# A change to a kernel

A Trainium2 kernel in raw Bass. Each change is traced through the code before it is run; then its result is given, and at the end why.

## The inputs

From the reference program:

~~~python
kernel_name = 'mk_xattn_seq_d4_seqx_r2_4c1af9'
~~~

The reference program's inputs, by name, type and shape:

~~~text
x: float32 [8, 512, 512]
ctx_2048: float32 [8, 512, 1024]
mask_S_fk1: float32 [512]
mask_S_fk0: float32 [512]
L0_xattn_Wq: float32 [512, 1024]
L0_xattn_Wk: float32 [1024, 1024]
L0_xattn_Wv: float32 [1024, 1024]
L0_xattn_Wo: float32 [1024, 512]
L0_xattn_bo: float32 [512]
L0_xattn_token_indices_A: int32 [2]
L0_xattn_token_indices_B: int32 [2]
L1_xattn_wq: float32 [512, 512]
L1_xattn_wk: float32 [1024, 128]
L1_xattn_wv: float32 [1024, 128]
L1_xattn_wo: float32 [512, 512]
L1_xattn_norm_w: float32 [512]
L2_xattn_wq: float32 [512, 512]
L2_xattn_wk: float32 [1024, 128]
L2_xattn_wv: float32 [1024, 128]
L2_xattn_wo: float32 [512, 512]
L2_xattn_norm_w: float32 [512]
L3_xattn_wq: float32 [512, 512]
L3_xattn_wk: float32 [1024, 128]
L3_xattn_wv: float32 [1024, 128]
L3_xattn_wo: float32 [512, 512]
L3_xattn_norm_w: float32 [512]
~~~

## The kernel

This version passes the check below. Parts that the changes do not touch are left out, as marked.

~~~python
from contextlib import ExitStack, contextmanager
import concourse.bass as bass
from concourse import mybir
P = 128
W = 512
F32 = mybir.dt.float32
F32R = mybir.dt.float32r
I32 = mybir.dt.int32
ALU = mybir.AluOpType
ACT = mybir.ActivationFunctionType
AX = mybir.AxisListType
B = 8
C = 512
CT = 1024
S = 512
INNER0 = 1024
INNER = 512
KV = 128
LAYERS = 3
PROJ = INNER0 + LAYERS * KV
KT = S // P
QT = S // P
CK = C // P
EPS = 1e-5
SUPPRESS = 20.0
DMA = 16
SHIFT = 96
BIAS = 64
def as_f32(ap):
    return ap.bitcast(F32)
def project_contexts(nc, ctx_t, wk, wv, k_scratch, v_scratch, first, bias, bias_rows):
# ... lines 32 to 34 left out
    KB = PROJ // P
# ... lines 36 to 41 left out
    START = [("c", 0), ("w", 0), *(("c", j) for j in range(1, NCH)), *(("w", n) for n in range(1, 5))]
    EARLY = 5
    LAST_RAW = RAW - 1
    BANKS = 4
    V_BANK = 2 * KB % BANKS
    with ExitStack() as mem:
        def sb(n, shape, dt):
            return mem.enter_context(nc.sbuf_tensor(f"{name}_{n}", shape, dt))
        def sem(n):
            return mem.enter_context(nc.semaphore(f"{name}_{n}"))
# ... lines 52 to 69 left out
        ps = mem.enter_context(nc.psum_tensor(f"{name}_ps", [P, BANKS, W], F32))
        raw_in = [sem(f"raw_in{i}") for i in range(RAW)]
        w_rounded = sem("w_rounded")
        w_split = sem("w_split")
# ... lines 74 to 110 left out
        def pairs(eng, body):
            body(0, False)
            with eng.Fori(1, PAIRS - 1) as bb:
                body(bb, False)
            body(PAIRS - 1, True)
# ... lines 116 to 119 left out
        block = mem.enter_context(nc.Block())
        @block.gpsimd
        def _(pool):
            for credit in (*k_stored, *v_stored):
                pool.sem_inc(credit, 1)
            pool.iota(key_i[:, :], pattern=[[1, PER]], base=0, channel_multiplier=PER).then_inc(key_made, 1)
# ... lines 126 to 359 left out
        self.T = inner // P
        self.H = P // head
        self.shared = shared_kv
        self.PASS = 4 * head // P
        self.NS = self.H // 2 * KT
        self.M = self.H * QT
        self.KHEADS = 1 if shared_kv else self.H
        assert self.M == 2 * self.NS and self.T % RING == 0
RING = 4
AHEAD = 3
def attention_layers(nc, name, kind, x_in, x_out, k_scratch, v_scratch, wq, wo, shared, norm_w=None,
                     bias=None):
    L, d, T, H, NS, M, PASS = kind.layers, kind.d, kind.T, kind.H, kind.NS, kind.M, kind.PASS
    N = L * B
    has_norm = norm_w is not None
    scale = d ** -0.5
    UT = T // RING
    PRE = (KT - 1, KT - 1) if has_norm else (KT,)
    SUMS = sum(PRE) - len(PRE)
    WO_AT = (1, 3)
    PARTS = 4
    SPLIT_AT = T - AHEAD
    LEAD = M + (12 if has_norm else 2)
    PLACES = (10, 10, M, M, 12) if has_norm else (M,) * T + (0,)
    FIRST = [sum(PLACES[:t]) for t in range(T + 1)]
# ... lines 385 to 388 left out
    SQ = CK
    MS = 1 + PARTS
    EARLIER = 1 if has_norm else 0
    LOAD_AT = 2 if has_norm else T - 4
    RS = 4 if kind.shared else 2
    RES = 4 if kind.shared else 2
    UR = CK // RES
    with ExitStack() as mem:
        def sb(n, shape, dt):
            return mem.enter_context(nc.sbuf_tensor(f"{name}_{n}", shape, dt))
        def sem(n):
            return mem.enter_context(nc.semaphore(f"{name}_{n}"))
        wq_hi, wq_lo = (w[:, :, 0:T * P] for w in shared["wq"])
        wo_hi = sb("wo_hi", [P, T, C], F32R)
        wo_lo = sb("wo_lo", [P, T, C], F32R)
        x_hi, x_lo = shared["x"]
        x_raw = shared["x_raw"]
        x_res = sb("x_res", [P, RS, S], F32)
        qn_hi = sb("qn_hi", [P, S], F32R)
        qn_lo = sb("qn_lo", [P, S], F32R)
        a_hi = sb("a_hi", [P, T, S], F32R)
        a_lo = sb("a_lo", [P, T, S], F32R)
        q_ops = sb("q_ops", [P, RING, H, PASS, S], F32R)
        k_ops = sb("k_ops", [P, RING, kind.KHEADS, PASS, S], F32R)
        v = sb("v", [P, KT, P], F32)
        probs = sb("probs", [P, NS, 2, S], F32)
        sums = sb("sums", [P, H // 2, 2, S], F32)
        stage = sb("stage", [P, 2, S], F32)
        results = sb("results", [P, RES, S], F32) if has_norm else stage
        max_cols = sb("max_cols", [P, 2, P + QT], F32)
        ident = sb("ident", [P, P], F32)
        ones = sb("ones", [P, P if has_norm else d], F32)
        if has_norm:
            w_raw = sb("w_raw", [P, 1, 4 * W], F32)
            qf = sb("qf", [P, S], F32)
            inv = sb("inv", [P, S], F32)
            sq = sb("sq", [P, CK, S], F32)
            ms = sb("ms", [P, 2, S], F32)
            nw = sb("nw", [P, CK], F32)
# ... lines 428 to 430 left out
            out_raw = sb("out_raw", [P, S], F32)
        ps = mem.enter_context(nc.psum_tensor(f"{name}_ps", [P, 8, W], F32))
        OUTB, DENB = 6, 3
        TURNB, QB = 2, 5
# ... lines 435 to 440 left out
        SUMB = OUTB
        OB = (0, 1, 3, 2)
        consts = sem("consts")
        consts_v = sem("consts_v")
        rows_in = sem("rows_in")
        rows_set = sem("rows_set")
        w_in = [sem(f"w_in{i}") for i in range(2)]
        nw_in = sem("nw_in")
        w_rounded = sem("w_rounded")
        w_split = sem("w_split")
        x_in_s = sem("x_in")
        x_hi_done = sem("x_hi_done")
        x_split = sem("x_split")
        sq_step = sem("sq_step")
        ssum_done = sem("ssum_done")
        ms_step = sem("ms_step")
        inv_done = sem("inv_done")
        q_proj = sem("q_proj")
        q_taken = sem("q_taken")
        q_hi = sem("q_hi")
        q_lo = sem("q_lo")
        q_in = [sem(f"q_in{i}") for i in range(RING)]
        k_in = [sem(f"k_in{i}") for i in range(RING)]
        v_in = sem("v_in")
        smax = sem("smax")
        reduced = sem("reduced")
        turned = sem("turned")
        shifted = sem("shifted")
        scored = sem("scored")
        exped = sem("exped")
        pv = sem("pv")
        summed = sem("summed")
        den_done = sem("den_done")
        den_taken = sem("den_taken")
        recip_done = sem("recip_done")
        normed = sem("normed")
        out_taken = sem("out_taken")
        o_hi = sem("o_hi")
        o_lo = sem("o_lo")
        o_proj = sem("o_proj")
        res_in = [sem(f"res_in{i}") for i in range(RS)]
        added = sem("added")
        stored = [sem(f"stored{i}") for i in range(RES)]
        def bank(i):
            return ps[:, i, :]
        def q_bank(t, early):
            return bank((QB, TURNB, OUTB)[t] if early else QB)
# ... lines 488 to 511 left out
        block = mem.enter_context(nc.Block())
# ... lines 513 to 542 left out
            def load_x(b):
                src = x_in[b].rearrange("(k p) s -> p k s", p=P)
                sp.dma_start(x_raw[:, :, :], src).then_inc(x_in_s, DMA)
# ... lines 546 to 668 left out
            def sum_squares(n):
                for k in range(1, CK):
                    pool.wait_ge(sq_step, n * SQ + k)
                    pool.tensor_tensor(sq[:, 0, :], sq[:, 0, :], sq[:, k, :], ALU.add).then_inc(sq_step, 1)
# ... lines 673 to 681 left out
            def rest_q(it, t):
                if has_norm:
                    pool.wait_ge(q_hi, it * T + t + 1)
                    pool.tensor_tensor(qn_lo[:, :], qf[:, :], as_f32(qn_hi[:, :]), ALU.subtract).then_inc(q_lo, 1)
            def rest_output(it, t):
                pool.wait_ge(o_hi, it * T + t + 1)
                pool.tensor_tensor(a_lo[:, t, :], stage[:, t % 2, :], as_f32(a_hi[:, t, :]), ALU.subtract)\
                    .then_inc(o_lo, 1)
            for t in range(AHEAD):
                rest_q(0, t)
            def normalise(it, t):
                pool.wait_ge(recip_done, (it * T + t + 1) * PARTS)
                pool.wait_ge(out_taken, 1 + it * T + t + 1)
                pool.tensor_tensor(stage[:, t % 2, :], out_raw[:, :], stage[:, t % 2, :], ALU.mult).then_inc(normed, 1)
# ... lines 696 to 730 left out
            def round_x(n, c):
                act.wait_ge(x_in_s, (n + 1) * DMA)
                act.activation(x_hi[:, c * XT:(c + 1) * XT, :], x_raw[:, c * XT:(c + 1) * XT, :], ACT.Copy).then_inc(x_hi_done, 1)
            def squares(n):
                act.wait_ge(x_in_s, (n + 1) * DMA)
                act.activation(sq[:, :, :], x_raw[:, :, :], ACT.Square).then_inc(sq_step, 1)
            def inv_rms(n):
                act.wait_ge(ms_step, MS * (n + 1))
                act.activation(inv[:, :], ms[:, 1, :], ACT.Sqrt, scale=scale * scale).then_inc(inv_done, 1)
# ... lines 740 to 751 left out
            def shift(it, t):
                act.wait_ge(turned, it * T + t + 1)
                for h in range(H):
                    ins = act.activation(q_ops[SHIFT:SHIFT + 1, t % RING, h, PASS - 1, :],
                                         ps[32 * h:32 * h + 1, TURNB, :], ACT.Copy)
                ins.then_inc(shifted, 1)
# ... lines 758 to 764 left out
            def take_outputs(it, t):
                act.wait_ge(pv, 1 + (it * T + t + 1) * KT)
                act.wait_ge(normed, 1 + it * T + t)
                act.activation(out_raw[:, :], bank(OUTB), ACT.Copy).then_inc(out_taken, 1)
            def round_output(it, t):
                act.wait_ge(normed, 1 + it * T + t + 1)
                act.activation(a_hi[:, t, :], stage[:, t % 2, :], ACT.Copy).then_inc(o_hi, 1)
# ... lines 772 to 839 left out
            def mean_square(n):
                dve.wait_ge(ssum_done, n + 1)
                dve.tensor_scalar(ms[:, 0, :], bank(SUMB), 1.0 / C, EPS, ALU.mult, ALU.add).then_inc(ms_step, 1)
            def invert_mean_square(n, i):
                w = S // PARTS
                if i == 0:
                    dve.wait_ge(ms_step, MS * n + 1)
                dve.reciprocal(ms[:, 1, i * w:(i + 1) * w], ms[:, 0, i * w:(i + 1) * w]).then_inc(ms_step, 1)
# ... lines 848 to 858 left out
            def reduce_max(it, p):
                it_m, t, n = max_place(it, p)
                dve.wait_ge(smax, max_count(it, p))
                col = n % QT + 32 * (n // QT)
                dve.tensor_reduce(max_cols[:, t % 2, col:col + 1], bank(max_bank(p)),
                                  AX.X, ALU.max, negate=True).then_inc(reduced, 1)
            def split_x(n, c):
                dve.wait_ge(x_hi_done, n * XC + c + 1)
                dve.tensor_tensor(x_lo[:, c * XT:(c + 1) * XT, :], x_raw[:, c * XT:(c + 1) * XT, :],
                                  as_f32(x_hi[:, c * XT:(c + 1) * XT, :]), ALU.subtract).then_inc(x_split, 1)
# ... lines 869 to 876 left out
            def normalise(it, t):
                dve.wait_ge(recip_done, (it * T + t + 1) * PARTS)
                dve.tensor_tensor(stage[:, t % 2, :], bank(OUTB), stage[:, t % 2, :], ALU.mult).then_inc(normed, 1)
# ... lines 880 to 968 left out
        def _(pe):
            bank_q = q_taken if has_norm else q_lo
            def sum_squares(n, parts=1):
                pe.wait_ge(sq_step, (n + 1) * SQ)
                for k in range(parts):
                    last = pe.matmul(bank(SUMB), ones[:, :], sq[:, k, :], start=(k == 0), stop=(k == parts - 1))
                last.then_inc(ssum_done, 1)
# ... lines 976 to 999 left out
            def turn(it, t):
                pe.wait_ge(reduced, (it * T + t + 1) * M)
                for q in range(QT):
                    last = pe.transpose(ps[:, TURNB, q * P:(q + 1) * P], max_cols[:, t % 2, q:q + P], ident[:, :])
                last.then_inc(turned, 1)
            def scores(it, t, n):
                s, kt, hp = t % RING, n // (H // 2), n % (H // 2)
# ... lines 1007 to 1014 left out
                for j in range(2):
                    h = 2 * hp + j
                    for p in range(PASS):
                        last = pe.matmul(bank(2 * (n % 2) + j), k_ops[:, s, k_head(h), p, kt * P:(kt + 1) * P],
                                         q_ops[:, s, h, p, :], start=(p == 0), stop=(p == PASS - 1))
                last.then_inc(scored, 1)
            def outputs(it, t, kt):
# ... lines 1022 to 1028 left out
                pe.wait_ge(exped, (it * T + t) * NS + (kt + 1) * (H // 2))
                for h in range(H):
                    c0 = (t if kind.shared else h) * d
                    last = pe.matmul(ps[h * d:(h + 1) * d, OUTB, :], v[:, kt, c0:c0 + d],
                                     probs[:, kt * (H // 2) + h // 2, h % 2, :],
                                     start=(kt == 0), stop=(kt == KT - 1), skip_group_check=True)
                last.then_inc(pv, 1)
            def denominators(it, t):
                late = range(PRE[0], KT)
                for kt in late:
                    for h in range(H):
                        pe.matmul(ps[h * d:(h + 1) * d, DENB, :], ones[:, 0:d],
                                  probs[:, kt * (H // 2) + h // 2, h % 2, :], start=(kt == late[0]), stop=False,
                                  skip_group_check=True)
                pe.wait_ge(summed, (it * T + t + 1) * SUMS)
                for h in range(H):
                    last = pe.matmul(ps[h * d:(h + 1) * d, DENB, :], ones[:, 0:d], sums[:, h // 2, h % 2, :],
                                     start=(len(late) == 0), stop=True, skip_group_check=True)
                last.then_inc(den_done, 1)
            def project_out(it, o, tiles):
                if OB[o] == TURNB and 0 in tiles:
                    pe.wait_ge(shifted, (it + 1) * T + 1)
                if OB[o] == DENB and 0 in tiles and not has_norm:
                    pe.wait_ge(den_taken, 1 + (it + 1) * T)
                for t in tiles:
                    for i, (w, a) in enumerate(((wo_hi, a_hi), (wo_hi, a_lo), (wo_lo, a_hi))):
                        last = pe.matmul(bank(OB[o]), w[:, t, o * P:(o + 1) * P], a[:, t, :],
                                         start=(t == 0 and i == 0), stop=(t == T - 1 and i == 2))
                if T - 1 in tiles:
                    last.then_inc(o_proj, 1)
            if has_norm:
                pe.wait_ge(consts, 2)
                pe.wait_ge(consts_v, 4)
                sum_squares(0, CK)
                pe.wait_ge(w_split, 1)
            for t in range(AHEAD):
                if has_norm and t == AHEAD - 1:
                    pe.wait_ge(ms_step, 1)
                project_q(0, t, first=(t == 0), early=True)
            if not has_norm:
                pe.wait_ge(consts, 4)
                pe.wait_ge(consts_v, 3)
                pe.wait_ge(rows_set, 3 * DMA)
            pe.wait_ge(bank_q, AHEAD)
# ... lines 1073 to 1076 left out
            def free_q(it, t):
                p = FIRST[t + 1] - (2 if not has_norm or t == 0 else 0)
                pe.wait_ge(reduced, max_count(it, last_use(QB, p)))
            def light_tile(it, t):
                p, half = FIRST[t], 4 + t
# ... lines 1082 to 1088 left out
                if t == 0:
                    pe.wait_ge(ms_step, MS * (it + 1) + 1)
# ... lines 1091 to 1162 left out
            with pe.Fori(0, N) as it:
                if has_norm:
# ... lines 1165 to 1169 left out
                    pe.wait_ge(w_split, WCH * (it // B + 1))
                    pe.wait_ge(o_lo, (it + 1) * T - 1)
# ... lines 1172 to 1181 left out
                    pe.wait_ge(o_lo, (it + 1) * T)
# ... lines 1183 to 1186 left out
                    for o in range(2, CK):
                        project_out(it, o, [0])
                        maxima(it, p + 3 * o)
                        project_out(it, o, [1])
                        maxima(it, p + 3 * o + 1)
                        project_out(it, o, [2])
                        maxima(it, p + 3 * o + 2)
                        project_out(it, o, [3])
                else:
                    for t in range(T):
                        head_tile(it, t)
                    pe.wait_ge(w_split, HALF)
                    pe.wait_ge(o_lo, (it + 1) * T - 2)
                    for o in range(CK - 1):
                        project_out(it, o, range(T - 2))
                    pe.wait_ge(o_lo, (it + 1) * T)
# ... lines 1203 to 1208 stand in the diff
    v_scratch = nc.dram_tensor("v_scratch", (B, KT, P, PROJ), F32, kind="Internal").ap()
    bias = dict(bo=a["bo"], rows=bias_rows, mask_a=a["mask_a"], mask_b=a["mask_b"], tok_a=a["tok_a"], tok_b=a["tok_b"])
    with ExitStack() as mem:
        def halves(n, shape):
            return [mem.enter_context(nc.sbuf_tensor(f"{n}_{part}", shape, F32R)) for part in ("hi", "lo")]
        shared = dict(wq=halves("wq", [P, CK, INNER0]), x=halves("x", [P, CK, S]))
        x_rows = a["x_t"][0].rearrange("(k p) s -> p k s", p=P)
        wq_rows = a["wq0"][0].rearrange("(k p) n -> p k n", p=P)
        first = [(x_rows[:, 2 * i:2 * i + 2, :], *(x[:, 2 * i:2 * i + 2, :] for x in shared["x"])) for i in range(2)]
        first += [(wq_rows[:, k:k + 1, :], *(w[:, k:k + 1, :] for w in shared["wq"])) for k in range(CK)]
        project_contexts(nc, a["ctx_t"], a["wk"], a["wv"], k_scratch, v_scratch, first, bias, bias["rows"])
# ... lines 1220 to 1227 stand in the diff
    from concourse.bass_utils import run_bass_kernel_spmd
    own = range(1, LAYERS + 1)
    arrays = {
        "x_t": inputs["x"].transpose(0, 2, 1),
        "ctx_t": inputs["ctx_2048"].transpose(0, 2, 1),
        "wk": np.concatenate([inputs["L0_xattn_Wk"]] + [inputs[f"L{i}_xattn_wk"] for i in own], axis=1),
        "wv": np.concatenate([inputs["L0_xattn_Wv"]] + [inputs[f"L{i}_xattn_wv"] for i in own], axis=1),
        "wq0": inputs["L0_xattn_Wq"][None],
        "wo0": inputs["L0_xattn_Wo"][None],
        "wq": np.stack([inputs[f"L{i}_xattn_wq"] for i in own]),
        "wo": np.stack([inputs[f"L{i}_xattn_wo"] for i in own]),
        "norm_w": np.stack([inputs[f"L{i}_xattn_norm_w"].reshape(CK, P).T for i in own]),
        "bo": inputs["L0_xattn_bo"].reshape(CK, P).T,
# ... lines 1241 to 1253 left out
~~~

## The check

Each version is built for the chip and then run in the instruction-level simulator with its race detector on. The run must end, and the outputs must be finite and agree with the reference within bounds. A version can fail by a data race, a semaphore race, a deadlock, NaN or inf, wrong values, a read of memory that it has not written, or a refusal by the build. The simulator fills memory that was never written with NaN and refuses most reads of bytes that still belong to an earlier tile. The race detector takes semaphore waits and drains, with what follows from them, as order. Queue order serves between TensorE's matmuls and transposes, except in the row-tile case below; on another engine it does not order a compute instruction's write after an earlier compute instruction's read, whatever the distance. It also counts as data races, when nothing orders them, two engines on one PSUM bank and 32-partition quadrant, reads included; two matmuls from different row tiles of one tiling mode into one bank and quadrant; and two Pool instructions in which different Q7 cores both read or both write the same 16 partitions, the cores being counted from each operand's start partition. A wait on an engine's compute instruction covers its earlier compute instructions. Most reads of SBUF or PSUM bytes last written under another tensor's name are refused, padding included.

## Change 1, to the kernel above

~~~diff
--- before.py
+++ after.py
@@ -1203,6 +1203,675 @@
                     for o in range(CK - 1):
                         project_out(it, o, range(T - 2, T))
                     project_out(it, CK - 1, range(T))
+def grouped_layers(nc, name, x_out, k_scratch, v_scratch, wq, wo, shared, norm_w):
+    L, d, T, H, NS, M = LAYERS, 32, INNER // P, 4, 8, 16
+    N, G = L * B, L * B * T
+    scale = d ** -0.5
+    LATE = KT - 1
+    SUMS = (LATE - 1) * (H // 2)
+    PARTS = 4
+    SQ, MS = CK, 1 + PARTS
+    LEAD = M + 6
+    LAG = T + 1
+    OUTB, FB, TURNB = 6, 7, 5
+    FIRST_QB = (FB, 0, 2)
+    FIRST_TURNB = 3
+    MAXB = (4, 5, 4, 5, 4, 5, 4, 5, 4, 5, 4, 5, 4, 4, 4, 5)
+    with ExitStack() as mem:
+        def sb(n, shape, dt):
+            return mem.enter_context(nc.sbuf_tensor(f"{name}_{n}", shape, dt))
+        def sem(n):
+            return mem.enter_context(nc.semaphore(f"{name}_{n}"))
+        wq_hi, wq_lo = (w[:, :, 0:T * P] for w in shared["wq"])
+        x_hi, x_lo = shared["x"]
+        x_raw = shared["x_raw"]
+        wo_hi, wo_lo = (w[:, :, T * P:T * P + C] for w in shared["wq"])
+        w_raw = sb("w_raw", [P, CK, T * P], F32)
+        nw = sb("nw", [P, CK], F32)
+        sq = sb("sq", [P, CK, S], F32)
+        ms = sb("ms", [P, 2, S], F32)
+        inv = sb("inv", [P, S], F32)
+        qf = sb("qf", [P, S], F32)
+        qn_hi = sb("qn_hi", [P, S], F32R)
+        qn_lo = sb("qn_lo", [P, S], F32R)
+        q_ops = sb("q_ops", [P, RING, H, S], F32R)
+        k_ops = sb("k_ops", [P, RING, S], F32R)
+        v = sb("v", [P, 2, KT, P], F32)
+        probs = sb("probs", [P, NS, 2, S], F32)
+        sums = sb("sums", [P, H // 2, 2, S], F32)
+        out_raw = sb("out_raw", [P, S], F32)
+        stage = sb("stage", [P, 2, S], F32)
+        a_hi = sb("a_hi", [P, 2, T, S], F32R)
+        a_lo = sb("a_lo", [P, 2, T, S], F32R)
+        x_res = sb("x_res", [P, 2, S], F32)
+        results = sb("results", [P, 2, S], F32)
+        max_cols = sb("max_cols", [P, 2, P + QT], F32)
+        ident = sb("ident", [P, P], F32)
+        ones = sb("ones", [P, P], F32)
+        ps = mem.enter_context(nc.psum_tensor(f"{name}_ps", [P, 8, W], F32))
+        consts = sem("consts")
+        consts_v = sem("consts_v")
+        w_in = sem("w_in")
+        nw_in = sem("nw_in")
+        w_rounded = sem("w_rounded")
+        w_split = sem("w_split")
+        x_in = sem("x_in")
+        x_rounded = sem("x_rounded")
+        x_split = sem("x_split")
+        sq_step = sem("sq_step")
+        ssum_done = sem("ssum_done")
+        ms_step = sem("ms_step")
+        inv_done = sem("inv_done")
+        q_proj = sem("q_proj")
+        q_taken = sem("q_taken")
+        q_hi = sem("q_hi")
+        q_lo = sem("q_lo")
+        q_in = [sem(f"q_in{i}") for i in range(RING)]
+        k_in = [sem(f"k_in{i}") for i in range(RING)]
+        v_in = sem("v_in")
+        smax = sem("smax")
+        reduced = sem("reduced")
+        turned = sem("turned")
+        shifted = sem("shifted")
+        scored = sem("scored")
+        exped = sem("exped")
+        pv = sem("pv")
+        summed = sem("summed")
+        den_done = sem("den_done")
+        den_taken = sem("den_taken")
+        out_taken = sem("out_taken")
+        recip_done = sem("recip_done")
+        normed = sem("normed")
+        o_hi = sem("o_hi")
+        o_lo = sem("o_lo")
+        o_proj = sem("o_proj")
+        res_in = [sem(f"res_in{i}") for i in range(2)]
+        added = sem("added")
+        stored = [sem(f"stored{i}") for i in range(2)]
+        def bank(i):
+            return ps[:, i, :]
+        def at(it, t):
+            return it + t // T, t % T
+        def tile_no(it, t):
+            return it * T + t
+        def there(it, t):
+            return not isinstance(it, int) or 0 <= it * T + t < G
+        def q_bank(it, t):
+            return bank(FIRST_QB[t] if isinstance(it, int) and it == 0 and t < AHEAD else FB)
+        def turn_bank(it, t):
+            return FIRST_TURNB if isinstance(it, int) and it == 0 and t == 0 else TURNB
+        def max_target(it, t, i):
+            return t + (LEAD + i) // M, (LEAD + i) % M
+        def out_block(it, t):
+            return it * T + t - LAG, it + (t - LAG) // T, (t - LAG) % T
+        def ring_uses(it):
+            return it + 1
+        def wait(engine, semaphore, value):
+            if not isinstance(value, int) or value > 0:
+                engine.wait_ge(semaphore, value)
+        def pairs(engine, batch):
+            for it in range(2):
+                batch(it, it)
+            with engine.Fori(1, N // 2 - 1) as j:
+                batch(2 * j, 0)
+                batch(2 * j + 1, 1)
+            for it in range(2):
+                batch(N - 2 + it, it)
+        def where(engine, it, par, r, work):
+            if isinstance(it, int):
+                if it % B == r:
+                    work()
+            elif par == r % 2:
+                with engine.If(it % B == r):
+                    work()
+        block = mem.enter_context(nc.Block())
+        @block.sync
+        def _(sp):
+            def load_k(it, t):
+                s = t % RING
+                for i, part in enumerate((0, 1, 0)):
+                    sp.dma_start(as_f32(k_ops[i * d:(i + 1) * d, s, :]),
+                                 k_scratch[it % B, INNER0 // P + it // B, part][t * d:(t + 1) * d, :])\
+                        .then_inc(k_in[s], DMA)
+            def load_q(it, t):
+                s = t % RING
+                sp.wait_ge(q_lo, tile_no(it, t) + 1)
+                for h in range(H):
+                    for i, part in enumerate((qn_lo, qn_hi, qn_hi)):
+                        sp.dma_start(as_f32(q_ops[i * d:(i + 1) * d, s, h, :]),
+                                     as_f32(part[h * d:(h + 1) * d, :])).then_inc(q_in[s], DMA)
+            def load_v(n, par):
+                src = v_scratch[n % B].rearrange("k p n -> p k n")
+                sp.dma_start(v[:, par, :, :], src[:, :, bass.ds(INNER0 + n // B * KV, KV)]).then_inc(v_in, DMA)
+            def load_x(n):
+                sp.dma_start(x_raw[:, :, :], x_out[n % B].rearrange("(k p) s -> p k s", p=P)).then_inc(x_in, DMA)
+            def load_wq(l):
+                sp.dma_start(w_raw[:, :, :], wq[l].rearrange("(k p) n -> p k n", p=P)).then_inc(w_in, DMA)
+                sp.dma_start(nw[:, :], norm_w[l]).then_inc(nw_in, DMA)
+            def load_wo(l):
+                sp.dma_start(w_raw[:, :, :], wo[l].rearrange("(k p) n -> p k n", p=P)).then_inc(w_in, DMA)
+            def load_residual(it, t):
+                n, b, o = out_block(it, t)
+                wait(sp, added, n - 1)
+                sp.dma_start(x_res[:, (t + 1) % 2, :], x_out[b % B][o * P:(o + 1) * P, :])\
+                    .then_inc(res_in[(t + 1) % 2], DMA)
+            def store(it, t):
+                n, b, o = out_block(it, t)
+                sp.wait_ge(added, n + 1)
+                sp.dma_start(x_out[b % B][o * P:(o + 1) * P, :], results[:, (t + 1) % 2, :])\
+                    .then_inc(stored[(t + 1) % 2], DMA)
+            def batch(it, par):
+                def next_wq():
+                    sp.wait_ge(w_split, 2 * ((it + 2) // B))
+                    load_wq((it + 2) // B)
+                def this_wo():
+                    sp.wait_ge(w_split, 2 * (it // B) + 1)
+                    load_wo(it // B)
+                for t in range(T):
+                    if there(it, t + AHEAD):
+                        wait(sp, scored, tile_no(it, t) * NS)
+                        load_k(*at(it, t + AHEAD))
+                    if there(it, t - LAG):
+                        load_residual(it, t)
+                    if there(it, t - LAG - 1):
+                        store(it, t - 1)
+                    if t == 1 and there(it, 2 * T):
+                        sp.wait_ge(x_split, (it + 2) * CK)
+                        load_x(it + 2)
+                    if t == 1 and there(it, T):
+                        wait(sp, pv, it * T * KT)
+                        load_v(it + 1, 1 - par)
+                    if t == 2:
+                        where(sp, it, par, 0, this_wo)
+                    if t == 3 and there(it, 2 * T):
+                        where(sp, it, par, B - 2, next_wq)
+                    if there(it, t + AHEAD):
+                        load_q(*at(it, t + AHEAD))
+                    if isinstance(it, int) and it == N - 1 and t == 0:
+                        sp.wait_ge(x_split, N * CK)
+                        load_x(N - 1)
+            load_wq(0)
+            for t in range(AHEAD):
+                load_k(0, t)
+            load_v(0, 0)
+            sp.wait_ge(sq_step, SQ)
+            load_x(1)
+            for t in range(AHEAD):
+                load_q(0, t)
+            pairs(sp, batch)
+            load_residual(N, 0)
+            store(N - 1, T - 1)
+            store(N, 0)
+            for o in range(CK):
+                sp.wait_ge(added, G - CK + o + 1)
+                sp.dma_start(x_out[B - 1][o * P:(o + 1) * P, :], sq[:, o, :]).then_inc(stored[0], DMA)
+            sp.wait_ge(stored[0], ((G - CK) // 2 + CK) * DMA)
+            sp.wait_ge(stored[1], (G - CK) // 2 * DMA)
+        @block.gpsimd
+        def _(pool):
+            pool.sem_inc(x_in, DMA)
+            pool.sem_inc(x_rounded, 2)
+            pool.sem_inc(x_split, CK)
+            pool.sem_inc(sq_step, SQ - 1)
+            pool.memset(ident[:, :], 0.0).then_inc(consts, 1)
+            pool.wait_ge(consts, 1)
+            pool.affine_select(out=ident[:, :], in_=ident[:, :], compare_op=ALU.not_equal, fill=1.0, base=0,
+                               pattern=[[-1, P]], channel_multiplier=1).then_inc(consts, 1)
+            def sum_squares(n):
+                for k in range(1, CK):
+                    pool.wait_ge(sq_step, n * SQ + k)
+                    pool.tensor_tensor(sq[:, 0, :], sq[:, 0, :], sq[:, k, :], ALU.add).then_inc(sq_step, 1)
+            def sum_probs(it, t, n):
+                g, hp = tile_no(it, t), n % (H // 2)
+                if n >= H:
+                    pool.wait_ge(summed, g * SUMS + n - H + 1)
+                pool.wait_ge(exped, g * NS + n + 1)
+                pool.tensor_tensor(sums[:, hp], (probs if n < H else sums)[:, hp], probs[:, n], ALU.add)\
+                    .then_inc(summed, 1)
+            def rest_q(it, t):
+                pool.wait_ge(q_hi, tile_no(it, t) + 1)
+                pool.tensor_tensor(qn_lo[:, :], qf[:, :], as_f32(qn_hi[:, :]), ALU.subtract).then_inc(q_lo, 1)
+            def normalise(it, t):
+                g = tile_no(it, t)
+                pool.wait_ge(recip_done, (g + 1) * PARTS)
+                pool.wait_ge(out_taken, g + 1)
+                pool.tensor_tensor(stage[:, t % 2, :], out_raw[:, :], stage[:, t % 2, :], ALU.mult).then_inc(normed, 1)
+            def rest_output(it, t, par):
+                pool.wait_ge(o_hi, tile_no(it, t) + 1)
+                pool.tensor_tensor(a_lo[:, par, t, :], stage[:, t % 2, :], as_f32(a_hi[:, par, t, :]), ALU.subtract)\
+                    .then_inc(o_lo, 1)
+            def batch(it, par):
+                for t in range(T):
+                    if there(it, t - 2):
+                        rest_output(*at(it, t - 2), par if t >= 2 else 1 - par)
+                    if isinstance(it, int) and it == 0 and t == 0:
+                        sum_squares(1)
+                    if t == T - 1 and there(it, 2 * T):
+                        sum_squares(it + 2)
+                    sum_probs(it, t, 2)
+                    sum_probs(it, t, 3)
+                    if there(it, t + AHEAD):
+                        rest_q(*at(it, t + AHEAD))
+                    sum_probs(it, t, 4)
+                    sum_probs(it, t, 5)
+                    if there(it, t - 1):
+                        normalise(*at(it, t - 1))
+            for t in range(AHEAD):
+                rest_q(0, t)
+            pairs(pool, batch)
+            rest_output(N - 1, T - 2, 1)
+            normalise(N - 1, T - 1)
+            rest_output(N - 1, T - 1, 1)
+        @block.scalar
+        def _(act):
+            def round_wq(l):
+                act.wait_ge(w_in, (2 * l + 1) * DMA)
+                act.wait_ge(nw_in, (l + 1) * DMA)
+                for k in range(CK):
+                    last = act.activation(wq_hi[:, k, :], w_raw[:, k, :], ACT.Copy, scale=nw[:, k:k + 1])
+                last.then_inc(w_rounded, 1)
+            def round_wo(l):
+                act.wait_ge(w_in, (2 * l + 2) * DMA)
+                for k in range(T):
+                    last = act.activation(wo_hi[:, k, :], w_raw[:, k, :], ACT.Copy)
+                last.then_inc(w_rounded, 1)
+            def round_x(n, i):
+                act.wait_ge(x_in, (n + 1) * DMA)
+                act.activation(x_hi[:, 2 * i:2 * i + 2, :], x_raw[:, 2 * i:2 * i + 2, :], ACT.Copy)\
+                    .then_inc(x_rounded, 1)
+            def squares(n):
+                act.wait_ge(x_in, (n + 1) * DMA)
+                act.activation(sq[:, :, :], x_raw[:, :, :], ACT.Square).then_inc(sq_step, 1)
+            def inv_rms(n):
+                act.wait_ge(ms_step, MS * (n + 1))
+                act.activation(inv[:, :], ms[:, 1, :], ACT.Sqrt, scale=scale * scale).then_inc(inv_done, 1)
+            def round_q(it, t):
+                g = tile_no(it, t)
+                act.wait_ge(q_taken, g + 1)
+                it_p, t_p = at(it, t - 1)
+                if there(it_p, t_p):
+                    act.wait_ge(q_in[t_p % RING], ring_uses(it_p) * (3 * H * DMA))
+                act.activation(qn_hi[:, :], qf[:, :], ACT.Copy).then_inc(q_hi, 1)
+            def shift(it, t, half):
+                act.wait_ge(turned, tile_no(it, t) + 1)
+                for h in range(2 * half, 2 * half + 2):
+                    last = act.activation(q_ops[SHIFT:SHIFT + 1, t % RING, h, :],
+                                          ps[32 * h:32 * h + 1, turn_bank(it, t), :], ACT.Copy)
+                last.then_inc(shifted, 1)
+            def exponential(it, t, n):
+                g = tile_no(it, t)
+                act.wait_ge(scored, g * NS + n + 1)
+                if n < 2:
+                    wait(act, summed, (g - 1) * SUMS + n + 1)
+                act.activation(probs[:, n], ps[:, 2 * (n % 2):2 * (n % 2) + 2, :], ACT.Exp).then_inc(exped, 1)
+            def take_outputs(it, t):
+                g = tile_no(it, t)
+                act.wait_ge(pv, (g + 1) * KT)
+                wait(act, normed, g)
+                act.activation(out_raw[:, :], bank(OUTB), ACT.Copy).then_inc(out_taken, 1)
+            def take_denominators(it, t):
+                g = tile_no(it, t)
+                act.wait_ge(den_done, g + 1)
+                wait(act, o_lo, g - 1)
+                act.activation(stage[:, t % 2, :], bank(FB), ACT.Copy).then_inc(den_taken, 1)
+            def round_output(it, t, par):
+                act.wait_ge(normed, tile_no(it, t) + 1)
+                act.activation(a_hi[:, par, t, :], stage[:, t % 2, :], ACT.Copy).then_inc(o_hi, 1)
+            def batch(it, par):
+                for t in range(T):
+                    exponential(it, t, 0)
+                    if there(it, t - 2):
+                        round_output(*at(it, t - 2), par if t >= 2 else 1 - par)
+                    if there(it, t - 1):
+                        take_outputs(*at(it, t - 1))
+                        take_denominators(*at(it, t - 1))
+                    exponential(it, t, 1)
+                    if isinstance(it, int) and it == 0 and t == 0:
+                        squares(1)
+                    if t == 1 and there(it, T):
+                        act.wait_ge(q_taken, (it + 1) * T)
+                        inv_rms(it + 1)
+                    exponential(it, t, 2)
+                    exponential(it, t, 3)
+                    if there(it, t + AHEAD):
+                        round_q(*at(it, t + AHEAD))
+                    if t == 1:
+                        where(act, it, par, 1, lambda: round_wo(it // B))
+                    exponential(it, t, 4)
+                    if t == 0 and there(it, T):
+                        round_x(it + 1, 0)
+                    if t == 2 and there(it, 2 * T):
+                        squares(it + 2)
+                    exponential(it, t, 5)
+                    if t == 0 and there(it, T):
+                        round_x(it + 1, 1)
+                        where(act, it, par, B - 1, lambda: round_wq(it // B + 1))
+                    exponential(it, t, 6)
+                    if there(it, t + 1):
+                        shift(*at(it, t + 1), 0)
+                    exponential(it, t, 7)
+                    if there(it, t + 1):
+                        shift(*at(it, t + 1), 1)
+            squares(0)
+            round_wq(0)
+            inv_rms(0)
+            for t in range(AHEAD):
+                round_q(0, t)
+            shift(0, 0, 0)
+            shift(0, 0, 1)
+            pairs(act, batch)
+            round_output(N - 1, T - 2, 1)
+            take_outputs(N - 1, T - 1)
+            take_denominators(N - 1, T - 1)
+            round_output(N - 1, T - 1, 1)
+        @block.vector
+        def _(dve):
+            dve.memset(max_cols[:, :, :], 0.0).then_inc(consts_v, 1)
+            dve.memset(ones[:, :], 1.0).then_inc(consts_v, 1)
+            dve.memset(as_f32(q_ops[SHIFT:P, :, :, :]), 0.0).then_inc(consts_v, 1)
+            dve.memset(as_f32(k_ops[SHIFT:P, :, :]), 1.0).then_inc(consts_v, 1)
+            def rest_wq(l):
+                dve.wait_ge(w_rounded, 2 * l + 1)
+                for k in range(CK):
+                    last = dve.scalar_tensor_tensor(out=wq_lo[:, k, :], in0=w_raw[:, k, :], scalar=nw[:, k:k + 1],
+                                                    in1=as_f32(wq_hi[:, k, :]), op0=ALU.mult, op1=ALU.subtract)
+                last.then_inc(w_split, 1)
+            def rest_wo(l):
+                dve.wait_ge(w_rounded, 2 * l + 2)
+                for k in range(T):
+                    last = dve.tensor_tensor(wo_lo[:, k, :], w_raw[:, k, :], as_f32(wo_hi[:, k, :]), ALU.subtract)
+                last.then_inc(w_split, 1)
+            def mean_square(n, from_bank):
+                dve.wait_ge(ssum_done, n + 1)
+                dve.tensor_scalar(ms[:, 0, :], bank(from_bank), 1.0 / C, EPS, ALU.mult, ALU.add).then_inc(ms_step, 1)
+            def invert_mean_square(n, i):
+                w = S // PARTS
+                if i == 0:
+                    dve.wait_ge(ms_step, MS * n + 1)
+                dve.reciprocal(ms[:, 1, i * w:(i + 1) * w], ms[:, 0, i * w:(i + 1) * w]).then_inc(ms_step, 1)
+            def take_q(it, t):
+                g = tile_no(it, t)
+                dve.wait_ge(q_proj, g + 1)
+                wait(dve, q_lo, g)
+                dve.wait_ge(inv_done, it + 1)
+                dve.tensor_tensor(qf[:, :], q_bank(it, t), inv[:, :], ALU.mult).then_inc(q_taken, 1)
+            def reduce_max(no, t, n, b):
+                dve.wait_ge(smax, no + 1)
+                col = n % QT + 32 * (n // QT)
+                dve.tensor_reduce(max_cols[:, t % 2, col:col + 1], bank(b), AX.X, ALU.max, negate=True)\
+                    .then_inc(reduced, 1)
+            def maximum(it, t, i):
+                t_m, n = max_target(it, t, i)
+                if there(it, t_m):
+                    reduce_max(tile_no(it, t) * M + LEAD + i, t_m, n, MAXB[i])
+            def split_x(n, k):
+                dve.wait_ge(x_rounded, 2 * n + k // 2 + 1)
+                dve.tensor_tensor(x_lo[:, k, :], x_raw[:, k, :], as_f32(x_hi[:, k, :]), ALU.subtract)\
+                    .then_inc(x_split, 1)
+            def reciprocal(it, t, i):
+                if there(it, t):
+                    n = S // PARTS
+                    if i == 0:
+                        dve.wait_ge(den_taken, tile_no(it, t) + 1)
+                    part = stage[:, t % 2, i * n:(i + 1) * n]
+                    dve.reciprocal(part, part).then_inc(recip_done, 1)
+            def add_result(it, t):
+                n, b, o = out_block(it, t)
+                i = (t + 1) % 2
+                uses = it * (T // 2) + (t - LAG) // 2
+                dve.wait_ge(o_proj, n + 1)
+                dve.wait_ge(res_in[i], (uses + 1) * DMA)
+                wait(dve, stored[i], uses * DMA)
+                dve.tensor_tensor(results[:, i, :], bank(FB if there(it, t) else 0), x_res[:, i, :], ALU.add)\
+                    .then_inc(added, 1)
+            def batch(it, par):
+                first = isinstance(it, int) and it == 0
+                for t in range(T):
+                    maximum(it, t, 0)
+                    if t == 0 and not first:
+                        invert_mean_square(it + 1, 2) if there(it, T) else None
+                    if t == 1 and there(it, T):
+                        split_x(it + 1, 3)
+                    maximum(it, t, 1)
+                    if t == 0 and not first and there(it, T):
+                        invert_mean_square(it + 1, 3)
+                    maximum(it, t, 2)
+                    reciprocal(*at(it, t - 1), 0)
+                    maximum(it, t, 3)
+                    maximum(it, t, 4)
+                    reciprocal(*at(it, t - 1), 1)
+                    if t == 1:
+                        where(dve, it, par, 1, lambda: rest_wo(it // B))
+                    maximum(it, t, 5)
+                    if there(it, t + AHEAD):
+                        take_q(*at(it, t + AHEAD))
+                    maximum(it, t, 6)
+                    if t == 0 and first:
+                        mean_square(1, FB)
+                    if t == T - 1 and there(it, 2 * T):
+                        mean_square(it + 2, FB)
+                    maximum(it, t, 7)
+                    maximum(it, t, 8)
+                    reciprocal(*at(it, t - 1), 2)
+                    maximum(it, t, 9)
+                    maximum(it, t, 10)
+                    reciprocal(*at(it, t - 1), 3)
+                    maximum(it, t, 11)
+                    if t == 0 and first:
+                        for i in range(PARTS):
+                            invert_mean_square(1, i)
+                    if t == 0 and there(it, T):
+                        split_x(it + 1, 0)
+                    maximum(it, t, 12)
+                    if t == T - 1 and there(it, 2 * T):
+                        invert_mean_square(it + 2, 0)
+                    if t == 0 and there(it, T):
+                        split_x(it + 1, 1)
+                    maximum(it, t, 13)
+                    if t == T - 1 and there(it, 2 * T):
+                        invert_mean_square(it + 2, 1)
+                    if t == 0 and there(it, T):
+                        split_x(it + 1, 2)
+                        where(dve, it, par, B - 1, lambda: rest_wq(it // B + 1))
+                    maximum(it, t, 14)
+                    if there(it, t - LAG):
+                        add_result(it, t)
+                    maximum(it, t, 15)
+            rest_wq(0)
+            mean_square(0, OUTB)
+            for i in range(PARTS):
+                invert_mean_square(0, i)
+            for t in range(AHEAD):
+                take_q(0, t)
+            for no in range(LEAD):
+                reduce_max(no, no // M, no % M, 4 + no % 2)
+            pairs(dve, batch)
+            for i in range(PARTS):
+                reciprocal(N - 1, T - 1, i)
+            add_result(N, 0)
+            dve.wait_ge(x_in, (N + 1) * DMA)
+            for o in range(CK):
+                dve.wait_ge(o_proj, G - CK + o + 1)
+                dve.tensor_tensor(sq[:, o, :], bank(1 + o), x_raw[:, o, :], ALU.add).then_inc(added, 1)
+        @block.tensor
+        def _(pe):
+            def sum_squares(n, b, parts=1):
+                pe.wait_ge(sq_step, (n + 1) * SQ)
+                for k in range(parts):
+                    last = pe.matmul(bank(b), ones[:, :], sq[:, k, :], start=(k == 0), stop=(k == parts - 1))
+                last.then_inc(ssum_done, 1)
+            def project_q(it, t, tiles=range(CK)):
+                if not there(it, t):
+                    return
+                if 0 in tiles:
+                    wait(pe, den_taken, tile_no(it, t) - AHEAD)
+                if 0 in tiles and t == 0:
+                    pe.wait_ge(w_split, 2 * (it // B) + 1)
+                for k in tiles:
+                    if t == 0:
+                        pe.wait_ge(x_split, it * CK + k + 1)
+                    for i, (w, x) in enumerate(((wq_hi, x_hi), (wq_hi, x_lo), (wq_lo, x_hi))):
+                        last = pe.matmul(q_bank(it, t), w[:, k, t * P:(t + 1) * P], x[:, k, :],
+                                         start=(k == 0 and i == 0), stop=(k == CK - 1 and i == 2))
+                if CK - 1 in tiles:
+                    last.then_inc(q_proj, 1)
+            def one_maximum(it, t, n, b):
+                s, h, q = t % RING, n // QT, n % QT
+                if n == 0:
+                    pe.wait_ge(k_in[s], ring_uses(it) * (3 * DMA))
+                    pe.wait_ge(q_in[s], ring_uses(it) * (3 * H * DMA))
+                pe.matmul(bank(b), q_ops[0:SHIFT, s, h, q * P:(q + 1) * P], k_ops[0:SHIFT, s, :],
+                          start=True, stop=True).then_inc(smax, 1)
+            def maximum(it, t, i):
+                t_m, n = max_target(it, t, i)
+                if there(it, t_m):
+                    no = tile_no(it, t) * M + LEAD + i
+                    if i == 15:
+                        pe.wait_ge(shifted, 2 * (tile_no(it, t) + 2))
+                    else:
+                        pe.wait_ge(reduced, no if i in (13, 14) else no - 1)
+                    one_maximum(*at(it, t_m), n, MAXB[i])
+            def turn(it, t):
+                if not there(it, t):
+                    return
+                g = tile_no(it, t)
+                if isinstance(it, int) and g >= G - 1:
+                    pe.wait_ge(reduced, G * M)
+                else:
+                    pe.wait_ge(reduced, (g - 1) * M + LEAD + 12)
+                for q in range(QT):
+                    last = pe.transpose(ps[:, TURNB, q * P:(q + 1) * P], max_cols[:, t % 2, q:q + P], ident[:, :])
+                last.then_inc(turned, 1)
+            def scores(it, t, n):
+                g, s, kt, hp = tile_no(it, t), t % RING, n // (H // 2), n % (H // 2)
+                if n < 2:
+                    pe.wait_ge(shifted, 2 * g + 1 + n)
+                wait(pe, exped, g * NS + n - 1)
+                for j in range(2):
+                    last = pe.matmul(bank(2 * (n % 2) + j), k_ops[:, s, kt * P:(kt + 1) * P], q_ops[:, s, 2 * hp + j, :],
+                                     start=True, stop=True)
+                last.then_inc(scored, 1)
+            def outputs(it, t, kt, par):
+                if not there(it, t):
+                    return
+                g = tile_no(it, t)
+                if kt == 0:
+                    if t == 0:
+                        pe.wait_ge(v_in, (it + 1) * DMA)
+                    wait(pe, out_taken, g)
+                pe.wait_ge(exped, g * NS + (kt + 1) * (H // 2))
+                for h in range(H):
+                    last = pe.matmul(ps[h * d:(h + 1) * d, OUTB, :], v[:, par, kt, t * d:(t + 1) * d],
+                                     probs[:, kt * (H // 2) + h // 2, h % 2, :],
+                                     start=(kt == 0), stop=(kt == KT - 1), skip_group_check=True)
+                last.then_inc(pv, 1)
+            def denominators(it, t):
+                if not there(it, t):
+                    return
+                g = tile_no(it, t)
+                wait(pe, added, g - LAG + 1)
+                for h in range(H):
+                    pe.matmul(ps[h * d:(h + 1) * d, FB, :], ones[:, 0:d],
+                              probs[:, LATE * (H // 2) + h // 2, h % 2, :], start=True, stop=False,
+                              skip_group_check=True)
+                pe.wait_ge(summed, (g + 1) * SUMS)
+                for h in range(H):
+                    last = pe.matmul(ps[h * d:(h + 1) * d, FB, :], ones[:, 0:d], sums[:, h // 2, h % 2, :],
+                                     start=False, stop=True, skip_group_check=True)
+                last.then_inc(den_done, 1)
+            def out_part(o, par, tiles, b):
+                for t in tiles:
+                    for i, (w, a) in enumerate(((wo_hi, a_hi), (wo_hi, a_lo), (wo_lo, a_hi))):
+                        last = pe.matmul(bank(b), w[:, t, o * P:(o + 1) * P], a[:, par, t, :],
+                                         start=(t == 0 and i == 0), stop=(t == T - 1 and i == 2))
+                if T - 1 in tiles:
+                    last.then_inc(o_proj, 1)
+            def project_out(it, t, par, tile):
+                if not there(it, t - LAG):
+                    return
+                n, b, o = out_block(it, t)
+                if tile == 0:
+                    wait(pe, den_taken, tile_no(it, t))
+                    if there(it, t + AHEAD):
+                        pe.wait_ge(q_taken, tile_no(it, t) + AHEAD + 1)
+                    if t == T - 1 and there(it, 2 * T):
+                        pe.wait_ge(ms_step, MS * (it + 2) + 1)
+                    if o == 0:
+                        pe.wait_ge(w_split, 2 * (b // B) + 2)
+                        pe.wait_ge(o_lo, (b + 1) * T)
+                out_part(o, par if t == 0 else 1 - par, [tile], FB)
+            def batch(it, par):
+                for t in range(T):
+                    scores(it, t, 0)
+                    maximum(it, t, 0)
+                    outputs(*at(it, t - 1), KT - 1, par if t > 0 else 1 - par)
+                    denominators(*at(it, t - 1))
+                    maximum(it, t, 1)
+                    scores(it, t, 1)
+                    maximum(it, t, 2)
+                    maximum(it, t, 3)
+                    project_q(*at(it, t + AHEAD), range(2))
+                    scores(it, t, 2)
+                    maximum(it, t, 4)
+                    project_q(*at(it, t + AHEAD), range(2, 3))
+                    maximum(it, t, 5)
+                    project_q(*at(it, t + AHEAD), range(3, 4))
+                    scores(it, t, 3)
+                    maximum(it, t, 6)
+                    outputs(it, t, 0, par)
+                    if isinstance(it, int) and it == 0 and t == 0:
+                        pe.wait_ge(q_taken, AHEAD + 1)
+                        sum_squares(1, FB)
+                    if t == T - 1 and there(it, 2 * T):
+                        pe.wait_ge(q_taken, tile_no(it, t) + AHEAD + 1)
+                        sum_squares(it + 2, FB)
+                    maximum(it, t, 7)
+                    scores(it, t, 4)
+                    maximum(it, t, 8)
+                    project_out(it, t, par, 0)
+                    maximum(it, t, 9)
+                    project_out(it, t, par, 1)
+                    scores(it, t, 5)
+                    maximum(it, t, 10)
+                    outputs(it, t, 1, par)
+                    maximum(it, t, 11)
+                    scores(it, t, 6)
+                    maximum(it, t, 12)
+                    project_out(it, t, par, 2)
+                    turn(*at(it, t + 1))
+                    maximum(it, t, 13)
+                    scores(it, t, 7)
+                    maximum(it, t, 14)
+                    outputs(it, t, 2, par)
+                    project_out(it, t, par, 3)
+                    maximum(it, t, 15)
+            pe.wait_ge(consts, 2)
+            pe.wait_ge(consts_v, 4)
+            sum_squares(0, OUTB, CK)
+            for t in range(AHEAD):
+                project_q(0, t)
+            for no in range(LEAD):
+                wait(pe, reduced, no - 1)
+                one_maximum(0, no // M, no % M, 4 + no % 2)
+                if no == M + 1:
+                    pe.wait_ge(reduced, M)
+                    for q in range(QT):
+                        last = pe.transpose(ps[:, FIRST_TURNB, q * P:(q + 1) * P], max_cols[:, 0, q:q + P], ident[:, :])
+                    last.then_inc(turned, 1)
+            pe.wait_ge(q_taken, AHEAD)
+            pairs(pe, batch)
+            outputs(N - 1, T - 1, KT - 1, 1)
+            denominators(N - 1, T - 1)
+            pe.wait_ge(exped, G * NS)
+            out_part(T - 1, 0, range(T), 0)
+            for o in range(CK):
+                out_part(o, 1, range(2), 1 + o)
+            pe.wait_ge(o_lo, G - 1)
+            for o in range(CK):
+                out_part(o, 1, [2], 1 + o)
+            pe.wait_ge(o_lo, G)
+            for o in range(CK):
+                out_part(o, 1, [3], 1 + o)
 def build(nc, a, out):
     k_scratch = nc.dram_tensor("k_scratch", (B, PROJ // P, 2, P, S), F32, kind="Internal").ap()
     bias_rows = nc.dram_tensor("bias_rows", (6, S), F32, kind="Internal").ap()
@@ -1220,8 +1889,7 @@
         shared["x_raw"] = mem.enter_context(nc.sbuf_tensor("x_raw", [P, CK, S], F32))
         attention_layers(nc, "a0", Kind(1, INNER0, 64, False), a["x_t"], out, k_scratch, v_scratch,
                          a["wq0"], a["wo0"], shared, bias=bias)
-        attention_layers(nc, "a1", Kind(LAYERS, INNER, 32, True), out, out, k_scratch, v_scratch,
-                         a["wq"], a["wo"], shared, norm_w=a["norm_w"])
+        grouped_layers(nc, "a1", out, k_scratch, v_scratch, a["wq"], a["wo"], shared, a["norm_w"])
 def kernel(**inputs):
     import numpy as np
     import concourse.bacc as bacc
~~~

### Trace

1. Hunk 1 adds `grouped_layers`: LAYERS=3, N=24 batches, T=4, G=96 tiles, NS=8, M=16, LEAD=22, LAG=5, SUMS=4. It has its own SBUF tensors, about 45 semaphores and one 8-bank PSUM tensor: banks 0-3 hold scores, 4/5 maxima and turn (TURNB 5), 6 OUTB, 7 FB (shared by q projection, denominators, sum of squares and output projection). `wo` now lives in the upper half of `shared["wq"]`. Hunk 2 calls it in place of the second `attention_layers`.

2. SBUF space per partition. Shared: wq halves 2×4×1024×4=32 KiB, x halves 2×8=16 KiB, x_raw 8 KiB, total 56. Local: w_raw 8, nw 16 B, sq 8, ms 4, inv 2, qf 2, qn 4, q_ops 4×4×2=32, k_ops 8, v 2×4×128×4=4, probs 8×2×2=32, sums 8, out_raw 2, stage 4, a_hi 16, a_lo 16, x_res 4, results 4, max_cols 2×132×4=1056 B, ident 0.5, ones 0.5. Sum 159+1.05, about 160 KiB. With 56 this is 216 KiB. Itemised: 8+8+4+2+2+4=28; +32=60; +8=68; +4=72; +32=104; +8=112; +2=114; +4=118; +32=150; +8=158; +1=159; plus 1056+16=1072 B. Total 56+159=215 KiB + 1072 B = 216.05 KiB.

3. Limit: the Trainium skill gives 224 KiB active and about 208 KiB usable after a 16 KiB descriptor scratch. 216.05 exceeds 208. Does the passing code show which limit applies? The old second call, has_norm, T=4, d=32, H=4, PASS=4·32/128=1, NS=2·4=8, KHEADS=1: wo_hi 4×512×4=8, wo_lo 8, x_res 4 slots=8, qn 4, a 8+8=16, q_ops 32, k_ops 8, v 2, probs 32, sums 8, stage 4, results 4 slots=8, max_cols 1, ident 0.5, ones 0.5, w_raw 8, qf 2, inv 2, sq 8, ms 4, nw. Sum: 16+8+4+16+32+8+2+32+8+4+8=138; +1+1=140; +8+2+2+8+4=164 KiB plus about 48 B. With 56 that is 220 KiB + 48 B. The passing code already uses over 220 KiB, so the limit in this build is not 208 and 216.05 fits. The count closes by the passing program's own larger sum.

4. Initial increments. `x_in` +16 and x_split +4, x_rounded +2 from pool stand for batch 0, done by `project_contexts` or the first layer; sq_step +3 stands for pool's three additions, which batch 0 skips. Who writes x_raw, x_hi, wq for batch 0? In layers, x for batch 0 is the output of a0, in `x_out[0]`; `has_norm` waits of the old code on `x_in_s` for n=0 and left-out lines decide whether a0's tail leaves x_raw, x_hi, x_lo, sq. New code: `squares(0)` waits `x_in >= 16`, met by the pool increment, and squares x_raw; `sum_squares(0, OUTB, CK)` uses all four blocks directly and SQ-1 credits plus one give 4. The old code has the same `sum_squares(0, CK)` with wait SQ=4, hence the old pool gave the same three credits. The handoff is the old design's; the lines are left out.

5. Pool credits and semaphore order: `sq_step` gets 3 early and then act's +1. `sum_squares(1)` in pool waits 4+1=5: squares(1) on act gives 5, k=1 adds 6, k=2 waits 6, 7, k=3 waits 7, 8. PE waits 8. Counts close. Batch 1's squares overwrite sq: act has no explicit wait on ssum_done(0), yet its place after `exponential(0,0,1)` follows scored, which follows PE's earlier sum_squares(0) on the same engine. Later, squares(it+2) at t=2: PE's sum_squares(it+1) ran at batch it-1, t=3; scored waits cover it.

6. First wq: `load_wq(0)` on sp writes w_raw; act waits w_in 16 and nw_in 16. wq_hi in place of a0's wq needs all a0 users finished; the Block end separates them. `load_wo(0)` at it=0, t=2 waits w_split ≥1 (rest_wq(0)). round_wo(0) runs at it%8==1, t=1, waits w_in 32. rest_wo then w_split 2. `load_wq(1)` at it=6, t=3: waits w_split 2·(8//8)=2. round_wq(1) at it=7, t=0, waits w_in 48. It overwrites wq_hi[.., 0:512] while PE's project_q for batch 7 may still read: at it=7, t=0 PE projects (7,3) ahead. In act order: round_q(7,3) occurs earlier in t=0, after exponential 3; it waits q_taken, which follows q_proj(7,3), the last read. round_wq stands after exponential(5). Closed. rest_wq writes wq_lo after w_rounded, itself after round_q. Closed.

7. wo overwritten by round_wo(l) at it=8l+1, t=1, on act after `round_q(it,t+3)`, before exponential 4. Who still reads wo_hi of layer l-1? Output of batch b is projected LAG=5 tiles later: batch 8l-1, blocks o=0..3 at tiles 4·8l+1 to 4·8l+4, that is (8l, 1..3) and (8l+1, 0). Last block at it=8l+1, t=0. Act at t=1 after exponential(3) has scored of tile t=1, following PE's project_out at t=0 in PE order. Closed. rest_wo follows. New use starts o=0 for b=8l at (8l+1, t=1) waiting w_split 2·l+2. PE at t=1 project_out tile 0 comes after scores 4, while round_wo comes before exponential 4: act needs exped 3 done, w_in. DVE rest_wo sits after maximum 4 in t=1. PE needs rest_wo before maximum 9; DVE reaches it with maxima up to 4 only. No cycle.

8. `where` with Python `it` runs eagerly; with Fori uses `engine.If(it % B == r)` with par filter. r=0 even, B-2=6 even, 1 and 7 odd. Middle js 1..10 cover it 2..21; `Fori(1, N//2-1)` is 1..10. Tail 22, 23. it=22: 22%8=6, next_wq is guarded by there(22, 3+... `there(it, 2*T)`): 22·4+8=96, not <96, skipped. it=23, B-1: guarded by there(it,T) 96, skipped. Correct. Symbolic `there` returns True; it=21: 21·4+8=92, plus t: `there(it, t+LAG)` not used; t+AHEAD ≤ 87+3 fine.

9. stored/res slot counts. Blocks n = tile-5, slot (t+1)%2 with n parity: tile 5 is t=1, slot 0, n=0. uses=it·2+(t-5)//2: tile 5: 2+(-4//2)=0 ✓; tile 6 (1,2): 2+(-3//2)=-2 →0, slot 1 ✓; tile 7: 1; tile 8 (2,0): 4+(-5//2=-3)=1 slot 1 ✓. Waits match. `load_residual` waits added n-1: x_res slot last read by block n-2, whose add makes added n-1 ✓. Final: (N,0) is tile 96, n=91, slot 1, uses 48-3=45 ✓. Stores: blocks 0..91, 46 each; total stored[0] (92//2+4)·16 ✓.

10. Residual and store order through DRAM: layer l+1 batch b loads x_out[b], stored in the tiles of the two batches after layer l's batch b. Does a wait hold the load after the store's completion? `load_x(n)` waits only x_split on sp. Stored waits are on dve `stored[i]>=uses·16` and reach sp through added. load_x(8) is issued at it=6,t=1; x_out[0]'s blocks were stored by tile 9; dve's wait for those uses by tile 11, and x_split(7), made at it=6, follows it. x_split wait value (6+2)·4=32 is batch 7's, so the chain closes. load_x(N-1) again at it=23,t=0 reads stored data of layer 1, closed alike; x_split 96.

11. x_raw overwritten by load_x(it+2) at it,t=1 after x_split(it+2)·4: batch it+1 split. squares(it+1) read x_raw earlier on act: at it-1, t=2, before round_x(it+1). x_rounded follows by act completion. Closed. For n=1: load_x(1) waits sq_step 4; does DVE use x_raw of batch 0? x_split credits stand. Closed.
x_hi overwritten by round_x(it+1) at it,t=0 after round_q(it,3). Closed, x_lo via x_rounded.

12. FB bank in one tile: denominators(t-1) waits added; take_denominators; project_q waits den_taken ≥ g-3 where g=tile+3, i.e. tile: covers tile-1 ✓; take_q; sum_squares waits q_taken ✓; project_out waits ms_step or q_taken ✓; add_result; next denominators waits added (tile-1+... g-LAG+1 with g=tile-1: tile-5, block tile-1-5 has n=tile-6, count tile-5 ✓). At tile 0, sum_squares(1) then project_q of tile 4 next waits den_taken(0); DVE mean_square(1) must precede denominators(0) writing FB at tile 1: added wait is non-positive. DVE's mean_square(1) follows maximum 6 of tile 0; PE at tile 0 maximum 9 waits reduced no-1=22+9-1, covering maximum 7 issued after mean_square. Closed. At the last tiles: without q_taken, tile 93+: den_taken suffices.
For t=3 tile, last sum_squares in it=21. Tile 95 with no project_q: project_out waits den_taken 95 ✓.

13. Maxima banks 4/5: MAXB[11]=5, 12,13,14=4, 15=5, next 0=4. turn uses 5 after maximum 12: waits reduced (g-1)·16+22+12, tile g-1 =current, i.e. maxima 0..11 reduced ✓ bank 5 free; also max_cols of g: maxima of tile g complete at index (g+1)·16 = current·16+32, ≤ +34 ✓. Max 13 (bank 4) waits no, so 12 reduced ✓; 15 waits shifted 2·(tile+2): both halves of tile+1 ✓, but act shift half 1 stands after exponential 7, which needs PE scores 7, before maximum 15 ✓. Next maximum 0, bank 4, waits no-1: previous 14 ✓. Maximum 12 waits no-1, so 10 reduced in bank 4 ✓. Maximum 1, bank 5, waits 15 ✓.
Last tiles: tile 94: (LEAD+i)//16 gives t+1 for i<10, t+2 at i≥10; tile 95 beyond, skipped, maxima total 96·16: tile 94 i=0..9 give 1504+22+10=1536 ✓. turn(95) waits G·M ✓. In tile 94, i≥10 skipped, so the DVE skips too ✓. turn(95) bank 5 is free.

14. max_cols slot reuse: tile g+2's maxima start at tile g index 10, after turn(g) at tile g-1; DVE waits smax by PE order ✓. Prologue: no=16..21 write slot 1 ✓; transposition at no=17 waits reduced 16 ✓, bank 3, no q left there (FIRST_QB 7,0,2) ✓. Scores(0,0) n=0 in banks 0,1 wait q_taken 3 ✓; scores n=1 wait shifted 2 ✓.

15. Unshifted exponent rows. q_ops row 96 carries -max; rows 97-127 are memset zero, and k_ops rows 96+ one ✓. PE one_maximum on rows 0:96; scores use 128. Does PE wait consts_v 4 ✓; does act's shift wait? turned follows ✓.

16. Slots of q_ops: load_q(t+3) into slot (t+3)%4, the tile t-1; load_k's wait scored tile·8 covers t-1's scores ✓ on sp, before load_q. q_lo guards qn. round_q waits q_in of the previous tile; ring_uses(it_p)=it_p+1 ✓. qn_lo overwrite: pool waits q_hi ✓. qf overwrite waits q_lo ✓, and q_hi precedes it.
k_in concurrent: slot semaphores, three DMAs each 48 ✓. v parity: load_v(it+1) waits pv it·16, previous batch ended ✓; v_in 16·(it+1): load_v(it+1) issued at t=1 with load_v(it) possibly incomplete? pv ≥ it·T·KT proves only batch it-1. load_v(it) was issued at it-1,t=1; is it complete before load_v(it+1) issues at it,t=1? sp waits at (it,1): scored tile·8, tile=4it+1, so all scores of (it,0), including n=7; PE reaches scores(it,0,7) after outputs(it,0,0), which waits v_in (it+1)·16 ✓. For it=0 likewise scored 8 ✓.

17. w_in and x_in single outstanding: load_wo waits w_split, after w_in. x_in: x_split. load_wq nw: overwritten after rest_wq ✓. res_in slot: load n waits added n-1 ✓. In the tail, load_x(23) again at t=0 of it=23 on x_in value 25·16 ✓.

18. stage slots: take_denominators(g) waits o_lo g-1: rest_output(g-2) ✓. o_lo is in order on pool. out_raw waits normed g ✓. a_hi parity: written for batch it while batch it-2's projection ended at (it-1+... block 3 of it-2 at (it,t=0)), PE tile 3 late; round_output(it,0) occurs in (it,t=2) ✓. project_out par: at t=0 block belongs to it-2, par ✓; else it-1, 1-par ✓. At t≥1, o_lo (b+1)·4 for b=it-1: rest_output(b,3) runs at (it,t=1) before sum_probs(2) ✓, needing normalise(b,3) at (it,0) ✓.

19. probs and sums reuse: exponential n<2 waits summed (g-1)·4+n+1, covering sum n=2,3 reading probs 0,1; PV on PE covers kt 0. Probs 2 and 3 of tile g: exponential n=2 overwrites while pool's sum n=2,3 of g-1 read it: n=0,1 waits cover 2,3 sums ✓. Probs 4,5: sums 4,5 of g-1 are read by pool; exp n=4 waits scored(4) after denominators(g-1), which waits summed g·4 ✓. PE reads of probs 0,1 by outputs(g-1,0): earlier than scores(g,0) ✓; probs 4,5 by outputs(g-1,2) ✓; probs 6,7 in outputs(g-1,3) and denominators, before scores(g,1) ✓. sums overwritten by sum(g,2) after exped(g·8+3), whose scores follow denominators(g-1) ✓.

20. Tail banks: out_part(3, par 0, bank 0) is tile-91 block (batch 22, o=3) at bank 0, add_result(96) uses 0 as there(N,0) false ✓. Banks 1-4 follow exped; bank 4 maxima all reduced ✓. a_lo of batch 23 tiles 0,1 before `o_lo ≥ G-1`: tiles 0,1 need o_lo 94; the den wait on summed(96) needs pool past rest_output(93), o_lo 94: pool places rest_output(t-2) before sums of tile 95 ✓. sq write after x_in 400: sq last read long before ✓.

21. Semaphore-race tests: increments to x_split, sq_step and others from pool credits versus act/dve: squares(0) increments sq_step concurrently with pool's credits; first waits are 4, needing all. x_rounded waits start at 3. x_split wait: pe waits k+1 for batch 0, met by the credit of 4, while split_x(1) increments come later, after PE work. Credits are ordered through consts. Closed.

22. Forecast: every printed chain closes. The riskiest access is bank FB's fourfold sharing, closed by `den_taken`, `q_taken`, `ms_step` and `added`; remaining doubt is the handoff on left-out lines. A pass is expected.

Verdict before the run: it passes the check (chance of passing: 70 in 100).

### Result

The version deadlocked.

~~~text
DeadlockException: Deadlock detected!
simulate(): machine quiescent with 19 timeline(s) still parked — deadlock:
  core 0 I-10202: parked on SemWait { wait: SyncWait { sync_type: semaphore, id: 187, ant_name: Some("a1_q_taken"), wait_mode: sem_ge_imm, wait_value: Some(9), wait_reg: None }, receive_overhead_ns: 4 }
  core 0 I-11510: parked on SemWait { wait: SyncWait { sync_type: semaphore, id: 177, ant_name: Some("a1_w_rounded"), wait_mode: sem_ge_imm, wait_value: Some(2), wait_reg: None }, receive_overhead_ns: 7 }
  core 0 I-13488: parked on SemWait { wait: SyncWait { sync_type: semaphore, id: 200, ant_name: Some("a1_reduced"), wait_mode: sem_ge_imm, wait_value: Some(108), wait_reg: None }, receive_overhead_ns: 29 }
[cut]
~~~

## Trying a fix

The printed waits form a ring at tile 5 (it=1, t=1); the message is cut after three of 19. `a1_q_taken` 9 is the scalar engine's `round_q` of tile 8, which stands before `round_wo(0)`. `a1_w_rounded` 2 is the vector engine's `rest_wo(0)`, which needs that `round_wo` and, through the added `where(dve, ...)` line, stands before `maximum` 5 and `take_q` of tile 8. `a1_reduced` 108 is the tensor engine's `maximum` 7: 5·16+22+7-1. Step 7 overlooked the `round_q` wait. A repair must put `take_q` before `rest_wo`. Moving `rest_wo` keeps `round_wo` in the scalar order that step 7 traced, and still precedes the `w_split` wait in `project_out`. The `wq` pair shows no such ring: `rest_wq` already follows `take_q`.

~~~diff
--- before.py
+++ after.py
@@ -1641,9 +1641,9 @@
                     maximum(it, t, 4)
                     reciprocal(*at(it, t - 1), 1)
-                    if t == 1:
-                        where(dve, it, par, 1, lambda: rest_wo(it // B))
                     maximum(it, t, 5)
                     if there(it, t + AHEAD):
                         take_q(*at(it, t + AHEAD))
+                    if t == 1:
+                        where(dve, it, par, 1, lambda: rest_wo(it // B))
                     maximum(it, t, 6)
                     if t == 0 and first:
~~~

With `take_q` of tile 8 first, `round_q` and `round_wo(0)` can run, then `rest_wo(0)`. The tensor engine may wait at `maximum` 8 for `reduced`, but `round_wo` needs only `scores` up to 3, which stand earlier, so no new ring appears. No count or space changes. Later batches, the `If` blocks and the tail have not been shown by the run, and a race there could have been hidden. A pass is likelier than not. Chance of passing: 77 in 100.

The patched version passed the check.

The pass bears out that `rest_wo` ahead of `take_q` closed the ring; the patched version was not run on a chip. This cures the fault: no wait is added or loosened. It gives up only the earlier place of `rest_wo`, and no other place shows the slip. Of the three printed waits only `a1_q_taken` and `a1_w_rounded` form the ring: the tensor engine's wait stands behind the vector engine's, and its projection of tile 8 was already issued. "A repair must put `take_q` before `rest_wo`" is too strict: by the printed waits, `round_wo` placed between `exponential(it, t, 3)` and `round_q` would open the ring too (not run). In the forecast, "needs only `scores` up to 3" is too narrow: `round_wo` also waits `w_in`, and `round_q`, ahead of it, waits `q_taken` and `q_in`.

## Why change 1 failed

Two in-order queues that exchange work both ways must not each wait first for what the other puts second. A wait stops everything behind it in its engine's queue, so `rest_wo` held back a `take_q` that it has no need of.

The rule comes from the code and the message. The Trainium skill's PSUM page calls the ScalarE and VectorE queues strict FIFO, so a chip would hang as well (not run). Before the change nothing had this crossing: the whole of `grouped_layers`, with both `batch` orders, is new.

The trace in hindsight. Step 7 went wrong. It states "PE needs rest_wo before maximum 9; DVE reaches it with maxima up to 4 only. No cycle." It tested TensorE against VectorE and assumed that ScalarE reaches `round_wo` freely: "act needs exped 3 done, w_in".

The same step had just placed `round_wo` "after `round_q(it,t+3)`", and `round_q` opens with `act.wait_ge(q_taken, g + 1)`. Putting the ScalarE and VectorE `batch` bodies side by side at `t == 1` shows the crossed order.

Step 6 had named the `q_taken` wait ahead of `round_wq`, but used it only against an overwrite. Step 7 did not carry that wait over to `round_wo`. Step 22's "every printed chain closes" falls with it.

To carry over. When a step on one engine and a step on another that waits for it are placed into schedules that also exchange other work, list every wait ahead of each in its own queue, and check that these waits close no ring, in which each queue waits for work that stands behind the next queue's wait.
